# Edge source lists streamed from DRAM through an eight-round SBUF shelf, replacing the fully resident int16 list

A Trainium2 kernel in raw Bass, reviewed for correctness before it was run.

## The reference

~~~python
import numpy as np
import jax
import jax.numpy as jnp
def _softmax(x, axis=-1):
    return jax.nn.softmax(x, axis=axis)
def _gelu(x):
    return jax.nn.gelu(x, approximate=True)
def _silu(x):
    return jax.nn.silu(x)
def _sigmoid(x):
    return jax.nn.sigmoid(x)
def _layernorm(x, axis=-1, eps=1e-05):
    m = jnp.mean(x, axis=axis, keepdims=True)
    v = jnp.var(x, axis=axis, keepdims=True)
    return (x - m) / jnp.sqrt(v + eps)
def _scatter_add(tgt, idx, src, axis=0):
    return tgt.at[idx].add(src)
def _segment_sum(src, seg, n):
    return jax.ops.segment_sum(src, seg, n)
kernel_name = 'mk_gps_d1_gnn_r8_6ba634'
def setup_inputs(seed: int=0):
    np.random.seed(seed)
    _w = jnp.asarray
    def _rec_inputs():
        import jax
        import jax.numpy as jnp
        _gk = jax.random.key(seed)
        x = -0.0003713 + 1 * jax.random.normal(jax.random.fold_in(_gk, 1), (6250, 256), jnp.float32)
        src = jax.random.randint(jax.random.fold_in(_gk, 2), (200000,), 0, 6250, jnp.int32)
        dst = jnp.minimum((6250 * jax.random.uniform(jax.random.fold_in(_gk, 3), (200000,)) ** 2.0).astype(jnp.int32), 49999)
        _o = jnp.argsort(dst, stable=True)
        src = src[_o]
        dst = dst[_o]
        return (x, src, dst)
    x, src, dst = _rec_inputs()
    def _L0_gnn_setup():
        import jax, jax.numpy as jnp
        import numpy as np
        N_NODES = 6250
        D = 256
        N_EDGES = 37500
        key = jax.random.key(seed)
        ks = jax.random.split(key, 6)
        s = 1.0 / np.sqrt(D)
        x = jax.random.normal(ks[0], (N_NODES, D), dtype=jnp.float32)
        edge_index = jax.random.randint(ks[1], (2, N_EDGES), 0, N_NODES, dtype=jnp.int64)
        W_l = jax.random.normal(ks[2], (D, D), dtype=jnp.float32) * s
        b_l = jnp.zeros((D,), dtype=jnp.float32)
        W_r = jax.random.normal(ks[3], (D, D), dtype=jnp.float32) * s
        W_ln = jax.random.normal(ks[4], (D, D), dtype=jnp.float32) * s
        return {'x': x, 'edge_index': edge_index, 'W_l': W_l, 'b_l': b_l, 'W_r': W_r, 'W_ln': W_ln}
    _L0_gnn_all = _L0_gnn_setup()
    _L0_gnn_in = {k: v for k, v in _L0_gnn_all.items() if k in ('W_l', 'b_l', 'W_r', 'W_ln')}
    del _L0_gnn_all
    def _L0_mix_setup():
        import jax, jax.numpy as jnp
        import numpy as np
        MIDC = 256
        HEADS = 8
        HEADC = MIDC // HEADS
        EPS = 1e-05
        def _ln(x, gamma, beta):
            mu = jnp.mean(x, axis=-1, keepdims=True)
            var = jnp.var(x, axis=-1, keepdims=True)
            return (x - mu) * jax.lax.rsqrt(var + EPS) * gamma + beta
        key = jax.random.key(seed)
        ks = jax.random.split(key, 8)
        B, HW, C = (8, 512, MIDC)
        s = 1.0 / np.sqrt(C)
        return {'x': jax.random.normal(ks[0], (B, HW, C), jnp.float32), 'w_qkv': jax.random.normal(ks[1], (C, 3 * C), jnp.float32) * s, 'b_qkv': jnp.zeros((3 * C,), jnp.float32), 'kln_g': jnp.ones((HEADC,), jnp.float32), 'kln_b': jnp.zeros((HEADC,), jnp.float32), 'vln_g': jnp.ones((HEADC,), jnp.float32), 'vln_b': jnp.zeros((HEADC,), jnp.float32), 'w1': jax.random.normal(ks[2], (C, C), jnp.float32) * s, 'b1': jnp.zeros((C,), jnp.float32), 'w2': jax.random.normal(ks[3], (C, C), jnp.float32) * s, 'b2': jnp.zeros((C,), jnp.float32)}
    _L0_mix_all = _L0_mix_setup()
    _L0_mix_in = {k: v for k, v in _L0_mix_all.items() if k in ('w_qkv', 'b_qkv', 'kln_g', 'kln_b', 'vln_g', 'vln_b', 'w1', 'b1', 'w2', 'b2')}
    del _L0_mix_all
    def _L0_ffn_setup():
        import jax, jax.numpy as jnp
        import numpy as np
        B, S, D, F, E, K = (8, 256, 256, 1024, 8, 2)
        key = jax.random.key(seed)
        ks = jax.random.split(key, 10)
        s = 0.02
        return {'x': jax.random.normal(ks[0], (B, S, D), dtype=jnp.float32), 'Wr': jax.random.normal(ks[1], (D, E), dtype=jnp.float32) * s, 'W1s': jax.random.normal(ks[2], (D, F), dtype=jnp.float32) * s, 'b1s': jnp.zeros((F,), dtype=jnp.float32), 'W2s': jax.random.normal(ks[3], (F, D), dtype=jnp.float32) * s, 'b2s': jnp.zeros((D,), dtype=jnp.float32), 'W1p': jax.random.normal(ks[4], (E, D, F), dtype=jnp.float32) * s, 'b1p': jnp.zeros((E, F), dtype=jnp.float32), 'W2p': jax.random.normal(ks[5], (E, F, D), dtype=jnp.float32) * s, 'b2p': jnp.zeros((E, D), dtype=jnp.float32)}
    _L0_ffn_all = _L0_ffn_setup()
    _L0_ffn_in = {k: v for k, v in _L0_ffn_all.items() if k in ('Wr', 'W1s', 'b1s', 'W2s', 'b2s', 'W1p', 'b1p', 'W2p', 'b2p')}
    del _L0_ffn_all
    return {'x': x, 'src': src, 'dst': dst, 'L0_gnn_W_l': _L0_gnn_in['W_l'], 'L0_gnn_b_l': _L0_gnn_in['b_l'], 'L0_gnn_W_r': _L0_gnn_in['W_r'], 'L0_gnn_W_ln': _L0_gnn_in['W_ln'], 'L0_mix_w_qkv': _L0_mix_in['w_qkv'], 'L0_mix_b_qkv': _L0_mix_in['b_qkv'], 'L0_mix_kln_g': _L0_mix_in['kln_g'], 'L0_mix_kln_b': _L0_mix_in['kln_b'], 'L0_mix_vln_g': _L0_mix_in['vln_g'], 'L0_mix_vln_b': _L0_mix_in['vln_b'], 'L0_mix_w1': _L0_mix_in['w1'], 'L0_mix_b1': _L0_mix_in['b1'], 'L0_mix_w2': _L0_mix_in['w2'], 'L0_mix_b2': _L0_mix_in['b2'], 'L0_ffn_Wr': _L0_ffn_in['Wr'], 'L0_ffn_W1s': _L0_ffn_in['W1s'], 'L0_ffn_b1s': _L0_ffn_in['b1s'], 'L0_ffn_W2s': _L0_ffn_in['W2s'], 'L0_ffn_b2s': _L0_ffn_in['b2s'], 'L0_ffn_W1p': _L0_ffn_in['W1p'], 'L0_ffn_b1p': _L0_ffn_in['b1p'], 'L0_ffn_W2p': _L0_ffn_in['W2p'], 'L0_ffn_b2p': _L0_ffn_in['b2p']}
def reference(x, src, dst, L0_gnn_W_l, L0_gnn_b_l, L0_gnn_W_r, L0_gnn_W_ln, L0_mix_w_qkv, L0_mix_b_qkv, L0_mix_kln_g, L0_mix_kln_b, L0_mix_vln_g, L0_mix_vln_b, L0_mix_w1, L0_mix_b1, L0_mix_w2, L0_mix_b2, L0_ffn_Wr, L0_ffn_W1s, L0_ffn_b1s, L0_ffn_W2s, L0_ffn_b2s, L0_ffn_W1p, L0_ffn_b1p, L0_ffn_W2p, L0_ffn_b2p):
    import jax
    import jax.numpy as jnp
    def _L0_gnn_ref(x, edge_index, W_l, b_l, W_r, W_ln):
        import jax, jax.numpy as jnp
        import numpy as np
        N_NODES = 6250
        D = 256
        N_EDGES = 37500
        n = x.shape[0]
        src = edge_index[0]
        dst = edge_index[1]
        msg_sum = jax.ops.segment_sum(x[src], dst, num_segments=n)
        cnt = jax.ops.segment_sum(jnp.ones_like(dst, dtype=x.dtype), dst, num_segments=n)
        mean = msg_sum / jnp.maximum(cnt, 1.0)[:, None]
        sage = mean @ W_l.T + b_l + x @ W_r.T
        out = jax.nn.relu(sage)
        out = out @ W_ln.T
        out = out + x
        return jax.nn.relu(out)
    def _L0_mix_ref(x, w_qkv, b_qkv, kln_g, kln_b, vln_g, vln_b, w1, b1, w2, b2):
        import jax, jax.numpy as jnp
        import numpy as np
        MIDC = 256
        HEADS = 8
        HEADC = MIDC // HEADS
        EPS = 1e-05
        def _ln(x, gamma, beta):
            mu = jnp.mean(x, axis=-1, keepdims=True)
            var = jnp.var(x, axis=-1, keepdims=True)
            return (x - mu) * jax.lax.rsqrt(var + EPS) * gamma + beta
        B, HW, C = x.shape
        bias = x
        qkv = (x @ w_qkv + b_qkv).reshape(B, HW, HEADS, 3 * HEADC)
        qkv = qkv.transpose(0, 2, 1, 3)
        q, k, v = jnp.split(qkv, 3, axis=-1)
        k = _ln(k, kln_g, kln_b)
        v = _ln(v, vln_g, vln_b)
        kv = jnp.einsum('bhnd,bhne->bhde', k, v) / HW
        out = jnp.einsum('bhnd,bhde->bhne', q, kv)
        out = out.transpose(0, 2, 1, 3).reshape(B, HW, C)
        ret = out + bias
        h = jax.nn.gelu(ret @ w1 + b1, approximate=False)
        return h @ w2 + b2 + bias
    def _L0_ffn_ref(x, Wr, W1s, b1s, W2s, b2s, W1p, b1p, W2p, b2p):
        import jax, jax.numpy as jnp
        import numpy as np
        B, S, D, F, E, K = (8, 256, 256, 1024, 8, 2)
        gelu = lambda t: jax.nn.gelu(t, approximate=False)
        shared = gelu(x @ W1s + b1s) @ W2s + b2s
        rw = jax.nn.softmax(x @ Wr, axis=-1)
        topw, topi = jax.lax.top_k(rw, K)
        topw = topw / jnp.sum(topw, axis=-1, keepdims=True)
        mask = jnp.sum(jax.nn.one_hot(topi, E, dtype=topw.dtype) * topw[..., None], axis=-2)
        h = gelu(jnp.einsum('bsd,edf->bsef', x, W1p) + b1p)
        priv = jnp.einsum('bsef,efd->bsed', h, W2p) + b2p
        routed = jnp.einsum('bsed,bse->bsd', priv, mask)
        return shared + routed
    edge_index = jnp.stack([src, dst])
    xn = _layernorm(x, axis=-1)
    x = x + _L0_gnn_ref(xn, edge_index, L0_gnn_W_l, L0_gnn_b_l, L0_gnn_W_r, L0_gnn_W_ln) + _L0_mix_ref(xn[None], L0_mix_w_qkv, L0_mix_b_qkv, L0_mix_kln_g, L0_mix_kln_b, L0_mix_vln_g, L0_mix_vln_b, L0_mix_w1, L0_mix_b1, L0_mix_w2, L0_mix_b2)[0]
    x = x + _L0_ffn_ref(_layernorm(x, axis=-1)[None], L0_ffn_Wr, L0_ffn_W1s, L0_ffn_b1s, L0_ffn_W2s, L0_ffn_b2s, L0_ffn_W1p, L0_ffn_b1p, L0_ffn_W2p, L0_ffn_b2p)[0]
    return x
_drawn_inputs = setup_inputs
def setup_inputs(seed=0):
    import zlib
    import numpy as np
    out = dict(_drawn_inputs(seed))
    spreads = {'L0_gnn_b_l': (0.0, 0.393),
     'L0_mix_b_qkv': (0.0, 0.322),
     'L0_mix_kln_g': (1.0, 0.6),
     'L0_mix_kln_b': (0.0, 0.534),
     'L0_mix_vln_g': (1.0, 0.6),
     'L0_mix_vln_b': (0.0, 0.479),
     'L0_mix_b1': (0.0, 0.318),
     'L0_mix_b2': (0.0, 0.1),
     'L0_ffn_b1s': (0.0, 0.665),
     'L0_ffn_b2s': (0.0, 0.1),
     'L0_ffn_b1p': (0.0, 0.8),
     'L0_ffn_b2p': (0.0, 0.299)}
    factors = {}
    for name, (base, spread) in spreads.items():
        noise = np.random.default_rng([zlib.crc32(name.encode()), seed]).standard_normal(out[name].shape)
        drawn = base * np.exp(spread * noise) if base else spread * noise
        out[name] = jnp.asarray(drawn.astype(out[name].dtype))
    for name, factor in factors.items():
        out[name] = (out[name] * factor).astype(out[name].dtype)
    return out
~~~

## The kernel before

This version passed the check below.

Parts that the change does not touch are left out, as marked.

~~~python
import concourse.bass as bass
from concourse import mybir
from contextlib import ExitStack
F32 = mybir.dt.float32
I16 = mybir.dt.int16
I32 = mybir.dt.int32
U32 = mybir.dt.uint32
ALU = mybir.AluOpType
ACT = mybir.ActivationFunctionType
AX = mybir.AxisListType.X
RMAX = bass.bass_isa.ReduceOp.max
IND = bass.IndirectOffsetOnAxis
ds = bass.ds
P = 128
NODES, D = 6250, 256
EDGES = 200000
NT = -(-NODES // P)
NP = NT * P
KD = D // P
U = 6
RING = 4
KT = 7
KI = -(-NT // KT)
NKV = NT
SLOT = ((0, 1), (2, 3), (4, 5), (6,))
assert KI * KT == NT
NI = -(-EDGES // (P * U * RING))
NG = NI * RING
PADG = (NG * U * P - EDGES) // (U * P)
assert PADG < RING
TURN = RING * U
HEADS, HC = 8, 32
NH2 = 2 * HEADS
F = 1024
KF = F // P
E, TOPK = 8, 2
AHEAD = 2
PADROWS = NP + P
AREA = NP + P
SLOTS = E * AREA + P
BOTH = 2 * P
LAG = -(-(E * (BOTH - 1) + 1) // (TOPK * P))
PICK = LAG + 1
FIRST = PICK + 1
TILES = NT - 1
HOLD = TILES - 1
GO = HOLD + 3
CLOSE = GO + 1
BLANK = CLOSE + 1
OPEN = BLANK + 1
SINGLE = OPEN + 1
PAIRS = GO - FIRST
REST = TILES * TOPK - 2 * PAIRS
EACH = 4
STEPS = -(-((REST * P + E * (P - 1)) // P) // EACH) * EACH
TOTAL = SINGLE + STEPS // EACH
assert TOTAL < 64
LIST = 32
assert STEPS + AHEAD <= LIST
EPS = 1e-5
XCH = 7
EXT_AT = 1
BY_ACT = 4
RW = D + 2
WIN = 32
Q = U // 2
QW = Q * WIN
PARTS = [(2 * j, 2 * j + 1) for j in range(Q)]
BEYOND = 64
class Plan:
# ... lines 71 to 100 left out
    def behind(self):
        return self.eng.snap(self.q, min_val=1, max_val=NT)
    def part(self):
        return self.eng.snap(self.i, min_val=0, max_val=STEPS // EACH - 1)
    def start(self, marks):
# ... lines 106 to 129 left out
FIRSTS = ((0, HOLD), (GO, GO + 1))
SECONDS = ((1, HOLD + 1), (CLOSE, CLOSE + 1))
PAIRING = ((FIRST, GO),)
PICKING = ((PICK, GO - 1),)
ADDING = ((FIRST + 1, GO + 1),)
SPREADING = ((2, HOLD + 2), (OPEN, OPEN + 1))
# ... lines 136 to 160 left out
def gps_layer(nc, x, idx, dst, wl, bl, wr, wln, wkv, bkv, wq, bq, kvg, kvb, w1, b1, w2, b2, wrt,
# ... lines 162 to 164 left out
    with ctx:
        def sb(name, shape, dt=F32):
            return ctx.enter_context(nc.sbuf_tensor(name, shape, dt))
        def pb(name, shape):
            return ctx.enter_context(nc.psum_tensor(name, shape, F32))
        def sem(name):
            return ctx.enter_context(nc.semaphore(name))
        xn_d = nc.dram_tensor("xn_d", [NKV * P, D], F32, kind="Internal").ap()
        slot_d = nc.dram_tensor("slot_d", [SLOTS, RW], F32, kind="Internal").ap()
# ... lines 174 to 205 left out
        ring = [region[:, NT * D + b * U * RW:][:, 0:U * RW].rearrange("p (u d) -> p u d", d=RW) for b in range(RING)]
        at = 0
        w1p_s, w2p_s = [], []
        for h in range(2):
            w1p_s.append(region[:, at:at + KD * F].rearrange("p (k f) -> p k f", f=F))
            w2p_s.append(region[:, at + KD * F:at + 2 * KD * F].rearrange("p (j d) -> p j d", d=D))
            at += 2 * KD * F
        hid2_s = region[:, at:at + 2 * F].rearrange("p (j t) -> p j t", t=BOTH)
        at += 2 * F
        b2p_s = region[:, at:at + E * D].rearrange("p (e d) -> p e d", d=D)
        b1p_s = region[:, at + E * D:at + E * (D + KF)].rearrange("p (e j) -> p e j", j=KF)
        assert at + E * (D + KF) <= NT * D
        late = sb("late", [P, NT * RW])
        agg_s = late[:, :].rearrange("p (t d) -> p t d", d=RW)
        dst_s = sb("dst_s", [P, (NG + 2) * U], I16)
        row_s = sb("row_s", [P, (NG + 2) * U], mybir.dt.uint8)
        node_s = sb("node_s", [P, NG + 2])
        upper_s = sb("upper_s", [P, NG + 2])
        lower_s = sb("lower_s", [P, 2])
        idx_s = sb("idx_s", [P, RING, U], I32)
        list_s = sb("list_s", [P, (NI + 1) * TURN], I16)
        onehot = sb("onehot", [P, U, P])
        winhot = sb("winhot", [P, 2, U, WIN])
        placehot = sb("placehot", [P, 2, P])
        part_s = sb("part_s", [P, RW])
        NS = NG + 2
        span_s = sb("span_s", [1, 2 * NS], I32)
        word_s = sb("word_s", [1, 3, NI + 1], I32)
        hot_flat = onehot[:, :, :].rearrange("p a b -> p (a b)")
        tile_i = hot_flat[:, 0:2 * NS].bitcast(I32)
        xg_s = [late[:, (1 + h) * RW:][:, 0:RW] for h in range(2)]
        yg_s = [late[:, (3 + k) * RW:][:, 0:D] for k in range(EACH)]
        gb2_s = [late[:, (3 + EACH + h) * RW:][:, 0:D] for h in range(2)]
        tick_s = [late[0:1, (5 + EACH) * RW + h * KF:][:, 0:KF] for h in range(4)]
        pad_s = late[:, (6 + EACH) * RW:(7 + EACH) * RW]
        stok_s = [sb(f"stok_s{k}", [P, 1], I32) for k in range(EACH)]
        gate_s = [sb(f"gate_s{h}", [P, 1]) for h in range(2)]
        rows2_s = sb("rows2_s", [P, 2, RW])
        xfp_s = sb("xfp_s", [P, TOPK, RW])
        yg2_s = wkv_s[:, 0, :].rearrange("p (h d) -> p h d", d=D)
        xgt_s = wkv_s[:, 1, :].rearrange("p (k t) -> p k t", t=BOTH)
        stok2_s = sb("stok2_s", [P, 2], I32)
        next2_s = sb("next2_s", [P, 2], I32)
        gate2_s = sb("gate2_s", [P, 2])
# ... lines 250 to 309 left out
        OWN = (2, 3, 0, 1)
# ... lines 311 to 322 left out
                 p_h[0][:, :, :].rearrange("p a b -> p (a b)"), p_h[1][:, :, :].rearrange("p a b -> p (a b)"))[i % 4]
                for i in range(NT)]
        p_win, p_place = p_agg0[0:QW, 0:RW], p_agg1[:, 0:RW]
        p_mix, p_gnn = (p_a[:, i:i + 2, :].rearrange("p a b -> p (a b)") for i in (0, 2))
        HALF = KF // 2
        up_bank = (p_h[0], p_h[1], p_a)
        h_wide = [up_bank[j // 2 % 3][:, j % 2 * 2:j % 2 * 2 + 2, :].rearrange("p a b -> p (a b)") for j in range(KF)]
        h_one = [p_h[j // HALF][:, j % HALF, :] for j in range(KF)]
        y_bank = (p_y[:, 0, :], p_mix)
        own_bank = (p_y[:, 0, :], p_agg1[:, 0:D])
        WIDE, SEVERAL = 2 ** RING, 4 ** RING
        names = """wts wlate const dstin xin0 xin1 xin2 xin3 xin4 xin5 xin6 xn nrm xna xnst aggz ext extr span own_dve
            idxin idx oneh pass_ part placed added xoneh xpass rel wup
            wk wkc kvt kvtc proj kvn sq ssq ve sd kvp kvs kvc kvcs kvm at atc bqk bqc m1 c1
            xr xnr mean tm tc sage mix1 relu g1 mix2 x2 ve2 sd2 xf xfp txf xfc lg h gl y o ost
            mx ex sel cnt pos pay sc padi tab
            pick taken rows rin rb dt dtc dh dgl dy dyg dw1 dw2
            bp w1p0 w1p1 w2p0 w2p1 pads tok0 tok1 bias0 bias1 xg0 xg1 yt ytc yh ygl yy yg0 yg1 yg2 yg3 scat
            lu0 lu1 lu2 lu3 ld0 ld1 ld2 ld3 lh lgl ly lacc""".split()
        S = {n: sem(f"s_{n}") for n in names}
        s_row = [sem(f"s_row{b}") for b in range(RING)]
        block = ctx.enter_context(nc.Block())
        def rows(ap, t, n=P):
            return ap[ds(t * n, n), :]
        def at_group(it, b):
            return it * -RING + (RING * NI + 1 - b)
        def rounds(it, b):
            return it if b < PADG else it + 1
        def at_tile(p):
            return p * -1 + (NT - 1)
        loads = [(id_s[:, :], ident), (valid_s[:, :], valid), (iota_s[:, :], iota), (tcol_s[:, :], tcol),
                 (wkv_s[:, :, :], wkv), (bkv_s[:, :], bkv)]
        loads_late = [(triu_s[:, :], triu), (eoff_s[:, :], eoff), (wl_s[:, :, :], wl),
                      (wr_s[:, :, :], wr), (wln_s[:, :, :], wln), (bl_s[:, :], bl),
                      (wq_s[:, :, :], wq), (bq_s[:, :], bq), (kvg_s[:, :], kvg),
                      (kvb_s[:, :], kvb), (w1_s[:, :, :], w1), (b1_s[:, :], b1), (w2_s[:, :, :], w2),
                      (b2_s[:, :], b2), (wrt_s[:, :, :], wrt), (b1s_s[:, :], b1s),
                      (b2s_s[:, :], b2s), (hmask_s[:, :, :], hmask)]
        for i, of in enumerate((kvg, kvb)):
            for r in range(P // HC):
                loads_late.append((kcol_s[r * HC:(r + 1) * HC, i:i + 1], of[0:1, 0:HC].rearrange("o d -> d o")))
        WLATE = 16 * len(loads_late)
        WTS = 16 * len(loads)
        @block.sync
        def _(sp):
            for c in range(NT // XCH):
                sp.dma_start(x_s[:, c * XCH:(c + 1) * XCH, :],
                             x[c * XCH * P:(c + 1) * XCH * P, :].rearrange("(t p) d -> p t d", p=P)
                             ).then_inc(S[f"xin{c}"], 16)
                if c == EXT_AT:
                    sp.dma_start(dst32_s, dst).then_inc(S["dstin"], 16)
            sp.dma_start(list_s[:, :], idx).then_inc(S["idxin"], 16)
            for to, of in loads:
                sp.dma_start(to, of).then_inc(S["wts"], 16)
            sp.wait_ge(S["const"], 3)
            sp.dma_start(out[NP:NP + P // 2, :], zero_s[0:P // 2, :]).then_inc(S["ost"], 16)
            sp.wait_ge(S["xnst"], 16 * (NT // XCH))
            for to, of in loads_late:
                sp.dma_start(to, of).then_inc(S["wlate"], 16)
            sp.wait_ge(S["span"], 2)
            sp.wait_ge(S["rel"], 1)
            sp.dma_start(w1s_s[:, :, :], w1s).then_inc(S["wup"], 16)
            sp.dma_start(w2s_s[:, :, :], w2s).then_inc(S["wup"], 16)
            sp.wait_ge(S["kvt"], NT)
            sp.dma_start(b1p_s, b1p.rearrange("e p j -> p e j")).then_inc(S["bp"], 16)
            sp.dma_start(b2p_s, b2p.unsqueeze(0).to_broadcast([P, E, D])).then_inc(S["bp"], 16)
            e_r, o_r, picks = (sp.alloc_register(n) for n in ("expert", "first_row", "picks"))
            for r in (e_r, o_r, picks):
                sp.reg_mov(r, 0)
            plan = Plan(sp, first=FIRSTS, second=SECONDS, pick=PICKING)
            def look_up_pick():
                sp.reg_add(picks, picks, 1)
                sp.wait_ge(S["const"], 3)
                sp.wait_ge(S["pick"], picks)
                sp.reg_mov(e_r, sp.value_load(pick_s[0:1, 0:1], min_val=0, max_val=E - 1))
                sp.reg_mov(o_r, sp.value_load(pick_s[0:1, 1:2], min_val=0, max_val=SLOTS - BOTH))
                sp.sem_inc(S["taken"], 1)
            def load_pair():
                e = sp.snap(e_r, min_val=0, max_val=E - 1)
                o = sp.snap(o_r, min_val=0, max_val=SLOTS - BOTH)
                d = sp.snap(picks, min_val=1, max_val=PAIRS)
                sp.wait_ge(S["const"], 3)
                sp.wait_ge(S["rin"], d)
                sp.wait_ge(S["dt"], d)
                sp.wait_ge(S["sc"], 32 * d + 32 * (PICK - 1))
                sp.dma_start(rows2_s[:, :, :], slot_d[ds(o, BOTH), :].rearrange("(h p) w -> p h w", p=P)
                             ).then_inc(S["rows"], 16)
                sp.wait_ge(S["dh"], d * KF)
                sp.dma_start(w1p_s[0], w1p[ds(e, 1), :, :].squeeze(0).rearrange("(k p) f -> p k f", p=P)
# ... lines 412 to 415 left out
            def node(it):
                p, q = plan.tile(), plan.behind()
                with plan.during("first"):
                    sp.wait_ge(S["x2"], p + 1)
                    sp.dma_start(xr_s[:, :], rows(x, at_tile(p))).then_inc(S["xr"], 16)
                    sp.dma_start(xnr_s[:, :], rows(xn_d, at_tile(p))).then_inc(S["xnr"], 16)
                with plan.during("pick"):
                    look_up_pick()
                    load_pair()
                with plan.during("second"):
                    sp.wait_ge(S["o"], q + 1)
                    sp.dma_start(rows(out, q * -1 + NT), o_s[:, :]).then_inc(S["ost"], 16)
                with plan.opening():
                    opening()
# ... lines 430 to 490 left out
            def step(it):
                with plan.singles():
                    i = plan.part()
                    for k in range(EACH):
                        single(i, k)
                with sp.Else():
                    node(it)
            sp.wait_ge(S["c1"], 1)
            word = Word(sp, word_s[0:1, 0, :], WIDE * (TOTAL + 1) - 1)
            word.look_up(KI)
            with sp.Fori(KI, NI) as it:
                plan.look(word.now() >> RING)
                word.look_up(it + 1)
                step(it)
                plan.after()
            with plan.rest():
                with plan.left():
                    step(None)
                    plan.advance()
            for h in range(2):
                sp.wait_ge(S[f"w1p{h}"], 16 * (STEPS // 2 + 1))
                sp.wait_ge(S[f"w2p{h}"], 16 * (STEPS // 2 + 1))
                sp.wait_ge(S[f"xg{h}"], 16 * (STEPS // 2 + 1))
            sp.wait_ge(S["yh"], STEPS * KF + HALF)
            sp.wait_ge(S["yy"], STEPS)
            for e in (2, 3):
# ... lines 517 to 528 left out
        def _(pool):
# ... lines 530 to 535 left out
                last = nc.gpsimd.memset(ring[b][:, :, D:RW], 1.0)
            last.then_inc(S["const"], 1)
            pool.wait_ge(S["const"], 3)
            for i in (2, 3):
                pool.dma_start(out[NP + i * P // 4:NP + (i + 1) * P // 4, :], zero_s[0:P // 4, :]
                               ).then_inc(S["scat"], 16)
                pool.dma_start(slot_d[SLOTS - P + i:SLOTS - P + i + 1, 0:D], zero_s[0:1, :]).then_inc(S["sc"], 16)
            pool.wait_ge(S["ext"], 1)
            nc.gpsimd.partition_all_reduce(extr_s[:, :], ext_s[:, :], P, RMAX).then_inc(S["extr"], 1)
            pool.wait_ge(S["xnst"], 16 * (NT // XCH))
            group = pool.alloc_register("group")
            pool.reg_mov(group, 2 + PADG)
            def gather_edges(b):
                pool.wait_ge(S["const"], 3)
                pool.wait_ge(S["idx"], group)
                pool.wait_ge(S["pass_"], group)
                for u in range(U):
                    pool.indirect_dma_start(
                        out=ring[b][:, u, 0:D], out_offset=None, in_=xn_d,
                        in_offset=IND(ap=idx_s[:, b, u:u + 1], axis=0)).then_inc(s_row[b], 16)
                pool.reg_add(group, group, 1)
            for b in range(PADG, RING):
                gather_edges(b)
            with pool.Fori(1, KI) as it:
                for b in range(RING):
                    gather_edges(b)
            spread = pool.alloc_register("spread")
            def scatter_slots():
                pool.reg_add(spread, spread, 1)
# ... lines 565 to 569 left out
            def add_pair(h):
                pool.wait_ge(S["const"], 3)
                pool.wait_ge(S["dyg"], pairs)
                pool.wait_ge(S["scat"], added)
                pool.wait_ge(S["ost"], stored)
                pool.indirect_dma_start(out=out, out_offset=IND(ap=stok2_s[:, h:h + 1], axis=0),
                                        in_=yg2_s[:, h, :], in_offset=None, compute_op=ALU.add).then_inc(S["scat"], 16)
            def add_single(k):
                pool.wait_ge(S["const"], 3)
                pool.wait_ge(S[f"yg{k}"], units)
                pool.wait_ge(S["scat"], added)
                pool.wait_ge(S["ost"], 16 * (TILES + 1))
                pool.indirect_dma_start(out=out, out_offset=IND(ap=stok_s[k][:, 0:1], axis=0),
# ... lines 583 to 631 left out
        def _(act):
# ... lines 633 to 683 left out
            plan = Plan(act, first=FIRSTS, second=SECONDS, pair=PAIRING, pick=PICKING)
            def pair(at, between):
                act.reg_add(pairs, pairs, 1)
                k = act.snap(pairs, min_val=1, max_val=PAIRS)
# ... lines 688 to 695 left out
            def copy_pair():
                act.wait_ge(S["dt"], act.snap(pairs, min_val=0, max_val=PAIRS - 1) + 2)
                nc.scalar.activation(xgt_s[:, :, :].rearrange("p k t -> p (k t)"), p_t[:, :, :].rearrange("p a b -> p (a b)"),
                                     ACT.Copy).then_inc(S["dtc"], 1)
# ... lines 700 to 738 left out
            def node(it):
                p, q = plan.tile(), plan.behind()
# ... lines 741 to 814 left out
        def _(dve):
            V = nc.vector
# ... lines 817 to 819 left out
            def layer_norm(c):
# ... lines 821 to 826 left out
                own.step(i)
                V.tensor_scalar(ve_s[:, 0:XCH], mv_s[:, :, 1:2].squeeze(2), EPS, None, ALU.add).then_inc(S["ve"], 1)
                dve.wait_ge(S["sd"], c + 1)
                own.step(V.reciprocal(rs_s[:, 0:XCH], sd_s[:, 0:XCH]))
                V.scalar_tensor_tensor(out=nb_s[:, :], in0=mv_s[:, :, 0:1].squeeze(2), scalar=-1.0, in1=rs_s[:, 0:XCH],
                                       op0=ALU.mult, op1=ALU.mult).then_inc(S["nrm"], 1)
                for j in range(BY_ACT, XCH):
# ... lines 834 to 837 left out
            paired = by_group.rearrange("p g (j r) -> p g j r", r=2)
            def extents():
                dve.wait_ge(S["dstin"], 16)
                def pads_first(to):
                    V.tensor_copy(to[:, 0:2 * U], dst32_s[:, NG * U:])
                    return V.tensor_copy(to[:, 2 * U:], dst32_s[:, 0:NG * U])
                own.step(pads_first(dst_s))
                most, least = (ext_s[:, i * Q * NS:(i + 1) * Q * NS].rearrange("p (g j) -> p g j", j=Q) for i in range(2))
                for to, op in ((most, ALU.max), (least, ALU.min)):
                    last = V.tensor_reduce(to, paired, AX, op)
                own.step(last)
                V.tensor_scalar(ext_s[:, Q * NS:], ext_s[:, Q * NS:], -1.0, None, ALU.mult).then_inc(S["ext"], 1)
            dve.wait_ge(S["idxin"], 16)
            V.tensor_copy(idx_s[:, :, :].rearrange("p b u -> p (b u)"), list_s[:, 0:TURN]).then_inc(S["idx"], RING + 1)
            for c in range(NT // XCH):
                layer_norm(c)
                if c == EXT_AT:
                    extents()
            dve.wait_ge(S["wts"], WTS)
            dve.wait_ge(S["extr"], 1)
            most, neg = (extr_s[:, i * Q * NS:(i + 1) * Q * NS].rearrange("p (g j) -> p g j", j=Q) for i in range(2))
            V.tensor_reduce(gmax_s, most, AX, ALU.max)
            V.tensor_reduce(gneg_s, neg, AX, ALU.max)
            own.step(V.tensor_tensor(span4_s, most, neg, ALU.add))
            V.tensor_copy(tile_i[:, 0:NS], gmax_s)
            V.tensor_scalar(tile_i[:, NS:], gneg_s, -1.0, None, ALU.mult)
            own.step(V.tensor_reduce(wide_s, span4_s, AX, ALU.max))
            V.tensor_scalar(span_s[0:1, :], tile_i[0:1, :], 7, None, ALU.arith_shift_right).then_inc(S["span"], 1)
            dve.sem_inc(S["added"], 1)
            dve.sem_inc(S["part"], 1)
            own.step(V.tensor_tensor(flag_s, gmax_s, gneg_s, ALU.add))
            own.step(V.tensor_scalar(flag_s, flag_s, float(P), None, ALU.is_ge))
# ... lines 870 to 932 left out
            def window(g, b):
                V.tensor_tensor(winhot[:, b % 2, :, :], row_s[:, ds(g * U, U)].unsqueeze(2).to_broadcast([P, U, WIN]),
                                iota_s[:, 0:WIN].unsqueeze(1).to_broadcast([P, U, WIN]), ALU.is_equal)
                V.tensor_scalar(placehot[0:QW, b % 2, :], iota_s[0:QW, :], node_s[0:QW, ds(g, 1)], None, ALU.is_equal
                                ).then_inc(S["oneh"], 1)
            def add(t):
                a = agg_s[:, ds(t, 1), :]
# ... lines 940 to 951 left out
            def extra(g, hi):
                lo = dve.value_load(span_s[0:1, ds(g + NS, 1)], min_val=0, max_val=NT - 1)
                with dve.Fori(lo, dve.snap(hi + 1)) as t:
                    t = dve.snap(t, min_val=0, max_val=NT - 1)
                    hot(g, t).then_inc(S["xoneh"], 1)
                    dve.wait_ge(S["const"], 3)
                    dve.wait_ge(S["xpass"], xq)
                    own.step(add(t))
                    dve.reg_add(xq, xq, 1)
# ... lines 961 to 972 left out
                dve.reg_mov(wide, (edges[2] >> (b - 1)) & 1)
                with dve.If_eq(wide, 1):
                    extra(g, edges[4][b])
            def rest_later(edges):
                dve.reg_mov(wide0, (edges[2] >> (RING - 1)) & 1)
            def enter_edges(edges):
                finish(edges, -1)
                state(edges, 1)
                narrow(edges, 1)
                with dve.If_eq(wide0, 1):
                    extra(at_group(edges[0], 0), edges[4][0])
                keep_part(edges, 0)
                next_rows(edges[0] + 1, 0)
            def keep_part(edges, b):
                dve.wait_ge(S["const"], 3)
                dve.wait_ge(S["pass_"], RING * edges[0] + b + RING + 1)
                V.tensor_copy(part_s[0:QW, :], p_win).then_inc(S["part"], 1)
            def next_rows(at, b):
                V.tensor_copy(idx_s[:, b, :], list_s[:, ds(at * TURN + b * U, U)]).then_inc(S["idx"], 1)
            def finish(edges, b):
                it, _, bits, tiles, last = edges
                tile = last[b] if b >= 0 else dve.snap(tail_r, min_val=0, max_val=NT - 1)
                g = RING * it + b
                mixed = at_group(it, b)
                def ready():
                    dve.wait_ge(S["const"], 3)
                    dve.wait_ge(S["placed"], g + 1)
                    dve.wait_ge(S["added"], g + 1)
                with dve.If_eq(several[b % 2], 0):
                    ready()
                    add(tile).then_inc(S["added"], 1)
                with dve.Else():
                    ready()
                    a = agg_s[:, ds(tile, 1), :].squeeze(1)
                    V.scalar_tensor_tensor(out=a, in0=p_place, scalar=upper_s[:, ds(mixed, 1)], in1=a,
                                           op0=ALU.mult, op1=ALU.add)
                    own.step(V.tensor_scalar(lower_s[:, 0:1], upper_s[:, ds(mixed, 1)], -1.0, 1.0, ALU.mult, ALU.add))
                    t = dve.snap(tile - 1).with_bounds(min_val=0, max_val=NT - 1)
                    a = agg_s[:, ds(t, 1), :].squeeze(1)
                    V.scalar_tensor_tensor(out=a, in0=p_place, scalar=lower_s[:, 0:1], in1=a,
                                           op0=ALU.mult, op1=ALU.add).then_inc(S["added"], 1)
            def null_weights():
                dve.wait_ge(S["wk"], 1)
# ... lines 1016 to 1045 left out
            def kv_iteration(it):
                edges = begin(it)
                state(edges, 1)
                for b in range(RING):
                    keep_part(edges, b)
                    next_rows(it + 1, b)
                    for j in SLOT[b]:
                        m = KT * it + j
                        if m:
                            scale(m - 1)
                        squares(m)
                        if j == SLOT[b][0] and (it, b) != (KI - 1, RING - 1):
                            finish(edges, b)
                            if b == RING - 2:
                                look_up(it + 1)
                            if b < RING - 1:
                                state(edges, b + 2)
                            narrow(edges, b + 2)
                    if (it, b) != (KI - 1, RING - 1):
                        prepare_rest(edges, b + 1)
                rest_later(edges)
            null_weights()
            for it in range(KI):
                kv_iteration(it)
            scale(NT - 1)
            own.step(V.tensor_scalar(base_s[:, :], iota_s[:, 0:E], float(AREA), None, ALU.mult))
            pend, best, onef, cur, rows_f, was = (pickf_s[:, i, :] for i in range(6))
            own.step(V.tensor_copy(cur, base_s[0:1, :]), True)
            pairs, picks, e_next, e_now = (dve.alloc_register(n) for n in ("pairs", "picks", "expert_next", "expert_now"))
            for r, v in ((pairs, 0), (picks, 0), (e_next, 0), (e_now, 0)):
                dve.reg_mov(r, v)
            plan = Plan(dve, first=FIRSTS, second=SECONDS, pair=PAIRING, pick=PICKING)
            def pair_in():
                dve.reg_add(pairs, pairs, 1)
                dve.reg_mov(e_now, e_next)
                k = dve.snap(pairs, min_val=1, max_val=PAIRS)
                dve.wait_ge(S["const"], 3)
                dve.wait_ge(S["rows"], 16 * k)
                dve.wait_ge(S["dyg"], k)
                V.tensor_copy(next2_s[:, :], rows2_s[:, :, D:D + 1].squeeze(2).bitcast(I32))
                own.step(V.tensor_copy(gate2_s[:, :], rows2_s[:, :, D + 1:RW].squeeze(2)))
                dve.sem_inc(S["rin"], 1)
            def next_bias():
                e = dve.snap(e_next, min_val=0, max_val=E - 1)
                dve.wait_ge(S["const"], 3)
                dve.wait_ge(S["bp"], 32)
                V.tensor_copy(b1_h[0][:, :], b1p_s[:, ds(e, 1), :].squeeze(1)).then_inc(S["rb"], 1)
            def pick():
                dve.reg_add(picks, picks, 1)
# ... lines 1095 to 1156 left out
            at = p_t[:, :, :].rearrange("p (c a) b -> p c (a b)", c=KD)
            dve.wait_ge(S["at"], 1)
            for c, a in enumerate((mean_s, t1_s)):
                o = 1 - c
# ... lines 1161 to 1166 left out
            def mean(p, edges):
                t = at_tile(p)
                dve.wait_ge(S["added"], NG + 1 if edges is None else RING * edges[0] + 1)
                own.step(V.tensor_scalar(c_s[:, 0:1], agg_s[:, ds(t, 1), D:D + 1].squeeze(1), 1.0, None, ALU.max))
                own.step(V.reciprocal(c_s[:, 1:2], c_s[:, 0:1]))
# ... lines 1172 to 1261 left out
            def rows_in(h, s, n, free, count):
# ... lines 1263 to 1267 left out
                own.step(V.tensor_scalar(gb2_s[h], b2p_s[:, ds(e, 1), :].squeeze(1), gate_s[h][:, :], None, ALU.mult),
                         True)
                V.tensor_copy(b1_h[h][:, :], b1p_s[:, ds(e, 1), :].squeeze(1)).then_inc(S[f"bias{h}"], 1)
            def opening():
                padding()
# ... lines 1273 to 1276 left out
            def single(k):
# ... lines 1278 to 1281 left out
                dve.wait_ge(S["scat"], 32 * (PAIRS + 1) - 16 * (EACH - 1) + 16 * s)
                V.tensor_copy(stok_s[k][:, :], xg_s[h][:, D:D + 1].bitcast(I32)).then_inc(S[f"tok{h}"], 1)
                dve.wait_ge(S["const"], 3)
                dve.wait_ge(S["yy"], s + 1)
                V.scalar_tensor_tensor(out=yg_s[k], in0=y_bank[h], scalar=gate_s[h][:, :], in1=gb2_s[h],
                                       op0=ALU.mult, op1=ALU.add).then_inc(S[f"yg{k}"], 1)
            def begin_node(edges):
                with plan.during("first"):
                    mean(plan.tile(), edges)
# ... lines 1291 to 1302 left out
            def finish_node():
                with plan.during("first"):
                    gnn_mix(plan.tile())
                with plan.during("second"):
                    shared_out(plan.behind())
                with plan.during("first"):
                    normalise(plan.tile())
# ... lines 1310 to 1396 left out
        def _(pe):
# ... lines 1398 to 1420 left out
            def aggregate(edges, b):
# ... lines 1422 to 1426 left out
                with pe.If_eq(wide, 1):
                    hi = pe.value_load(span_s[0:1, ds(at_group(it, b), 1)], min_val=0, max_val=NT - 1)
                    lo = pe.value_load(span_s[0:1, ds(at_group(it, b) + NS, 1)], min_val=0, max_val=NT - 1)
                    with pe.Fori(lo, pe.snap(hi + 1)):
                        pe.wait_ge(S["const"], 3)
                        pe.wait_ge(S["added"], g + 1)
                        pe.wait_ge(S["xoneh"], xq)
                        sums(b).then_inc(S["xpass"], 1)
                        pe.reg_add(xq, xq, 1)
                pe.wait_ge(S["oneh"], g + 1)
                pe.wait_ge(S["part"], g + 1)
                window_sums(b).then_inc(S["pass_"], 1)
                if b == 0:
                    word.look_up(it + 1)
            def place(edges, b):
                g = RING * edges[0] + b
                pe.wait_ge(S["part"], g + 2)
                pe.wait_ge(S["added"], g + 1)
                mm(p_place, placehot[0:QW, b % 2, :], part_s[0:QW, :], start=True, stop=True).then_inc(S["placed"], 1)
            def transpose(to, of):
                return nc.tensor.transpose(to, of, id_s[:, :])
            def turn_x(m):
# ... lines 1449 to 1501 left out
            for c in range(KD):
                m = mm(p_t[:, 2 * c:2 * c + 2, :].rearrange("p a b -> p (a b)"), kv_s[:, c, :], wq_s[:, c, :],
                       start=True, stop=True)
            m.then_inc(S["at"], 1)
            for c in range(KD):
                m = mm(p_h[1][:, 0, c:c + 1], kv_s[:, c, :], bq_s[:, c:c + 1], start=True, stop=True)
# ... lines 1508 to 1529 left out
            pe.wait_ge(S["c1"], 1)
            pe.wait_ge(S["wup"], 32)
            def transpose_xf(p):
                pe.wait_ge(S["xf"], p)
# ... lines 1534 to 1589 left out
            def pair_rows():
                t = pe.snap(turned, min_val=1, max_val=NT)
                pe.wait_ge(S["rows"], 16 * pair_no() + 16)
                pe.wait_ge(S["tc"], t)
                for h in range(2):
# ... lines 1595 to 1626 left out
            def node(edges):
                p, q = plan.tile(), plan.behind()
# ... lines 1629 to 1666 left out
                with plan.during("second"):
                    pe.wait_ge(S["o"], q)
                    pe.wait_ge(S["dyg"], pe.snap(pairs, min_val=0, max_val=PAIRS) + 1)
                    shared_down(q, 0)
                    shared_down(q, 1)
# ... lines 1672 to 1707 left out
            def single(i, k):
# ... lines 1709 to 1712 left out
                for j in range(HALF, KF):
                    up(s, h, j)
                pe.wait_ge(S[f"yg{(k + 2) % EACH}"], i + (2 if k >= 2 else 1))
                pe.wait_ge(S[f"w2p{h}"], 16 * n + 16)
                for j in range(KF):
# ... lines 1718 to 1772 left out
            for m in range(E + 1):
                for j in range(HALF, KF):
                    own_up_product(m, j)
                if m == 0:
                    pe.wait_ge(S["added"], NG + 1)
                if m >= 2:
                    pe.wait_ge(S["lacc"], m - 1)
# ... lines 1780 to 1787 left out
_WEIGHTS = ["wl", "bl", "wr", "wln", "wkv", "bkv", "wq", "bq", "kvg", "kvb", "w1", "b1", "w2", "b2", "wrt",
            "w1s", "b1s", "w2s", "b2s", "w1p", "b1p", "w2p", "b2p"]
_CONSTS = ["ident", "triu", "valid", "iota", "tcol", "eoff", "hmask", "slot0"]
def kernel(**inputs):
    import numpy as np
    import concourse.bacc as bacc
    from concourse.bass_utils import run_bass_kernel_spmd as run
    v = {k: np.asarray(a) for k, a in inputs.items()}
    def by_rows(w):
        return w.reshape(w.shape[0] // P, P, -1).transpose(1, 0, 2)
    def column(b):
        return b.reshape(-1, P).T
    def wide(b):
        return np.broadcast_to(b.reshape(1, -1), (P, b.size))
    qkv = v["L0_mix_w_qkv"].reshape(D, HEADS, 3, HC)
    bqkv = v["L0_mix_b_qkv"].reshape(HEADS, 3, HC)
    x = np.zeros((NP, D), np.float32)
    x[:NODES] = v["x"]
    src = np.zeros(NG * U * P, np.int16)
    src[:EDGES] = v["src"]
    dst = np.full((NG + 2) * U * P, NP - 1, np.int32)
    dst[:EDGES] = v["dst"]
    slot0 = np.zeros((SLOTS, 2), np.int32)
    slot0[:, 0] = NP + np.arange(SLOTS) % P
    a = {
        "x": x,
        "idx": np.concatenate([src.reshape(NI, RING, U, P)[::-1, ::-1].reshape(NG * U, P).T, np.zeros((P, TURN), np.int16)], 1),
        "dst": dst.reshape((NG + 2) * U, P).T,
        "wl": by_rows(v["L0_gnn_W_l"].T), "bl": column(v["L0_gnn_b_l"]),
        "wr": by_rows(v["L0_gnn_W_r"].T), "wln": by_rows(v["L0_gnn_W_ln"].T),
        "wkv": by_rows(np.concatenate([qkv[:, :, 1].reshape(D, D), qkv[:, :, 2].reshape(D, D)], 1)),
        "bkv": np.concatenate([bqkv[:, 1].reshape(1, D), bqkv[:, 2].reshape(1, D)], 1),
        "wq": by_rows(qkv[:, :, 0].reshape(D, D).T), "bq": column(bqkv[:, 0].reshape(D)),
        "kvg": wide(np.concatenate([v["L0_mix_kln_g"], v["L0_mix_vln_g"]])),
        "kvb": wide(np.concatenate([v["L0_mix_kln_b"], v["L0_mix_vln_b"]])),
        "w1": by_rows(v["L0_mix_w1"]), "b1": column(v["L0_mix_b1"]),
        "w2": by_rows(v["L0_mix_w2"]), "b2": wide(v["L0_mix_b2"]),
        "wrt": by_rows(v["L0_ffn_Wr"]),
        "w1s": by_rows(v["L0_ffn_W1s"]), "b1s": column(v["L0_ffn_b1s"]),
        "w2s": by_rows(v["L0_ffn_W2s"]), "b2s": wide(v["L0_ffn_b2s"]),
        "w1p": v["L0_ffn_W1p"], "b1p": v["L0_ffn_b1p"].reshape(E, KF, P).transpose(0, 2, 1),
        "w2p": v["L0_ffn_W2p"], "b2p": v["L0_ffn_b2p"],
        "ident": np.eye(P, dtype=np.float32),
        "triu": np.triu(np.ones((P, P), np.float32), 1),
        "valid": (np.arange(NKV * P).reshape(NKV, P).T < NODES).astype(np.float32),
        "iota": np.broadcast_to(np.arange(P, dtype=np.float32), (P, P)),
        "tcol": np.concatenate([np.broadcast_to(P * np.arange(NT, dtype=np.float32), (P, NT)),
                                np.arange(P, dtype=np.float32)[:, None]], 1),
        "eoff": np.broadcast_to(NP * np.arange(E, dtype=np.float32), (P, E)),
# ... lines 1837 to 1841 left out
    for name in ["x", "idx", "dst"] + _WEIGHTS + _CONSTS:
        arr = np.ascontiguousarray(a[name])
        arrays[f"in_{name}"] = arr
        args[name] = nc.dram_tensor(f"in_{name}", arr.shape, mybir.dt.from_np(arr.dtype), kind="ExternalInput").ap()
    out = nc.dram_tensor("out_rows", (PADROWS, D), F32, kind="ExternalOutput").ap()
# ... lines 1847 to 1850 left out
~~~

## The change

The change frees SBUF by no longer keeping the whole edge source list resident as int16. Lists now sit in DRAM as int32, one `[P, U]` block per group, and an eight-round circular shelf `lists_s` holds the coming rounds. The sync engine loads round 0 straight into `idx_s`, fills seven shelves at the start, and then in every round refills the shelf just consumed with the list eight rounds ahead. The vector engine still copies each group from the shelf into `idx_s` for the gathers, now with no dtype conversion.

~~~diff
--- before.py
+++ after.py
@@ -27,9 +27,9 @@
 NI = -(-EDGES // (P * U * RING))
 NG = NI * RING
 PADG = (NG * U * P - EDGES) // (U * P)
 assert PADG < RING
-TURN = RING * U
+SHELF = 8
 HEADS, HC = 8, 32
 NH2 = 2 * HEADS
 F = 1024
 KF = F // P
@@ -222,9 +222,9 @@
         node_s = sb("node_s", [P, NG + 2])
         upper_s = sb("upper_s", [P, NG + 2])
         lower_s = sb("lower_s", [P, 2])
         idx_s = sb("idx_s", [P, RING, U], I32)
-        list_s = sb("list_s", [P, (NI + 1) * TURN], I16)
+        lists_s = sb("lists_s", [P, SHELF * RING, U], I32)
         onehot = sb("onehot", [P, U, P])
         winhot = sb("winhot", [P, 2, U, WIN])
         placehot = sb("placehot", [P, 2, P])
         part_s = sb("part_s", [P, RW])
@@ -331,9 +331,9 @@
         y_bank = (p_y[:, 0, :], p_mix)
         own_bank = (p_y[:, 0, :], p_agg1[:, 0:D])
         WIDE, SEVERAL = 2 ** RING, 4 ** RING
         names = """wts wlate const dstin xin0 xin1 xin2 xin3 xin4 xin5 xin6 xn nrm xna xnst aggz ext extr span own_dve
-            idxin idx oneh pass_ part placed added xoneh xpass rel wup
+            idxin lists idx oneh pass_ part placed added xoneh xpass rel wup
             wk wkc kvt kvtc proj kvn sq ssq ve sd kvp kvs kvc kvcs kvm at atc bqk bqc m1 c1
             xr xnr mean tm tc sage mix1 relu g1 mix2 x2 ve2 sd2 xf xfp txf xfc lg h gl y o ost
             mx ex sel cnt pos pay sc padi tab
             pick taken rows rin rb dt dtc dh dgl dy dyg dw1 dw2
@@ -347,8 +347,16 @@
         def at_group(it, b):
             return it * -RING + (RING * NI + 1 - b)
         def rounds(it, b):
             return it if b < PADG else it + 1
+        def shelf_of(it):
+            return (it * -1 + (NI - 1 + SHELF)) & (SHELF - 1)
+        SPANS = [[1, 1]]
+        for it in range(2, SHELF):
+            if shelf_of(it) + 1 == shelf_of(it - 1):
+                SPANS[-1][1] = it
+            else:
+                SPANS.append([it, it])
         def at_tile(p):
             return p * -1 + (NT - 1)
         loads = [(id_s[:, :], ident), (valid_s[:, :], valid), (iota_s[:, :], iota), (tcol_s[:, :], tcol),
                  (wkv_s[:, :, :], wkv), (bkv_s[:, :], bkv)]
@@ -370,9 +378,29 @@
                              x[c * XCH * P:(c + 1) * XCH * P, :].rearrange("(t p) d -> p t d", p=P)
                              ).then_inc(S[f"xin{c}"], 16)
                 if c == EXT_AT:
                     sp.dma_start(dst32_s, dst).then_inc(S["dstin"], 16)
-            sp.dma_start(list_s[:, :], idx).then_inc(S["idxin"], 16)
+            def first_lists():
+                for b in range(RING):
+                    sp.dma_start(idx_s[:, b, :], idx[RING * NI - 1 - b:RING * NI - b, :, :].squeeze(0)
+                                 ).then_inc(S["idxin"], 16)
+                for near, far in SPANS:
+                    rows, to = NI - 1 - far, shelf_of(far)
+                    n = RING * (far - near + 1)
+                    sp.dma_start(lists_s[:, RING * to:RING * to + n, :], idx[RING * rows:RING * rows + n, :, :].rearrange("g p u -> p g u")
+                                 ).then_inc(S["lists"], 16)
+            row_r, shelf_r = sp.alloc_register("list_rows"), sp.alloc_register("shelf")
+            def next_lists(it):
+                rev = it * -1 + (NI - 1)
+                sp.reg_mov(shelf_r, sp.snap((rev & (SHELF - 1)) * RING))
+                ahead = it * -1 + (NI - 1 - SHELF)
+                sp.reg_mov(row_r, sp.snap((ahead - ((ahead + 63) >> 6) * ahead) * RING))
+                sp.wait_ge(S["idx"], it * RING + (RING + 1))
+                sp.wait_ge(S["lists"], it * 16 + 16 * len(SPANS))
+                sp.dma_start(lists_s[:, ds(sp.snap(shelf_r, min_val=0, max_val=(SHELF - 1) * RING), RING), :],
+                             idx[ds(sp.snap(row_r, min_val=0, max_val=RING * (NI - 1)), RING), :, :].rearrange("g p u -> p g u")
+                             ).then_inc(S["lists"], 16)
+            first_lists()
             for to, of in loads:
                 sp.dma_start(to, of).then_inc(S["wts"], 16)
             sp.wait_ge(S["const"], 3)
             sp.dma_start(out[NP:NP + P // 2, :], zero_s[0:P // 2, :]).then_inc(S["ost"], 16)
@@ -382,8 +410,10 @@
             sp.wait_ge(S["span"], 2)
             sp.wait_ge(S["rel"], 1)
             sp.dma_start(w1s_s[:, :, :], w1s).then_inc(S["wup"], 16)
             sp.dma_start(w2s_s[:, :, :], w2s).then_inc(S["wup"], 16)
+            with sp.Fori(0, KI) as it:
+                next_lists(it)
             sp.wait_ge(S["kvt"], NT)
             sp.dma_start(b1p_s, b1p.rearrange("e p j -> p e j")).then_inc(S["bp"], 16)
             sp.dma_start(b2p_s, b2p.unsqueeze(0).to_broadcast([P, E, D])).then_inc(S["bp"], 16)
             e_r, o_r, picks = (sp.alloc_register(n) for n in ("expert", "first_row", "picks"))
@@ -500,8 +530,9 @@
             word.look_up(KI)
             with sp.Fori(KI, NI) as it:
                 plan.look(word.now() >> RING)
                 word.look_up(it + 1)
+                next_lists(it)
                 step(it)
                 plan.after()
             with plan.rest():
                 with plan.left():
@@ -544,8 +575,10 @@
             nc.gpsimd.partition_all_reduce(extr_s[:, :], ext_s[:, :], P, RMAX).then_inc(S["extr"], 1)
             pool.wait_ge(S["xnst"], 16 * (NT // XCH))
             group = pool.alloc_register("group")
             pool.reg_mov(group, 2 + PADG)
+            pool.sem_inc(S["idx"], RING + 1)
+            pool.wait_ge(S["idxin"], 16 * RING)
             def gather_edges(b):
                 pool.wait_ge(S["const"], 3)
                 pool.wait_ge(S["idx"], group)
                 pool.wait_ge(S["pass_"], group)
@@ -846,10 +879,8 @@
                 for to, op in ((most, ALU.max), (least, ALU.min)):
                     last = V.tensor_reduce(to, paired, AX, op)
                 own.step(last)
                 V.tensor_scalar(ext_s[:, Q * NS:], ext_s[:, Q * NS:], -1.0, None, ALU.mult).then_inc(S["ext"], 1)
-            dve.wait_ge(S["idxin"], 16)
-            V.tensor_copy(idx_s[:, :, :].rearrange("p b u -> p (b u)"), list_s[:, 0:TURN]).then_inc(S["idx"], RING + 1)
             for c in range(NT // XCH):
                 layer_norm(c)
                 if c == EXT_AT:
                     extents()
@@ -981,15 +1012,20 @@
                 narrow(edges, 1)
                 with dve.If_eq(wide0, 1):
                     extra(at_group(edges[0], 0), edges[4][0])
                 keep_part(edges, 0)
+                dve.wait_ge(S["lists"], edges[0] * 16 + 16 * (len(SPANS) + 2 - SHELF))
                 next_rows(edges[0] + 1, 0)
             def keep_part(edges, b):
                 dve.wait_ge(S["const"], 3)
                 dve.wait_ge(S["pass_"], RING * edges[0] + b + RING + 1)
                 V.tensor_copy(part_s[0:QW, :], p_win).then_inc(S["part"], 1)
-            def next_rows(at, b):
-                V.tensor_copy(idx_s[:, b, :], list_s[:, ds(at * TURN + b * U, U)]).then_inc(S["idx"], 1)
+            def next_rows(it, b):
+                if isinstance(it, int):
+                    at = shelf_of(it) * RING
+                else:
+                    at = dve.snap(shelf_of(it) * RING).with_bounds(min_val=0, max_val=(SHELF - 1) * RING)
+                V.tensor_copy(idx_s[:, b, :], lists_s[:, ds(at + (RING - 1 - b), 1), :].squeeze(1)).then_inc(S["idx"], 1)
             def finish(edges, b):
                 it, _, bits, tiles, last = edges
                 tile = last[b] if b >= 0 else dve.snap(tail_r, min_val=0, max_val=NT - 1)
                 g = RING * it + b
@@ -1063,8 +1099,9 @@
                             narrow(edges, b + 2)
                     if (it, b) != (KI - 1, RING - 1):
                         prepare_rest(edges, b + 1)
                 rest_later(edges)
+            dve.wait_ge(S["lists"], 16 * len(SPANS))
             null_weights()
             for it in range(KI):
                 kv_iteration(it)
             scale(NT - 1)
@@ -1802,17 +1839,17 @@
     qkv = v["L0_mix_w_qkv"].reshape(D, HEADS, 3, HC)
     bqkv = v["L0_mix_b_qkv"].reshape(HEADS, 3, HC)
     x = np.zeros((NP, D), np.float32)
     x[:NODES] = v["x"]
-    src = np.zeros(NG * U * P, np.int16)
+    src = np.zeros((NG + RING) * U * P, np.int32)
     src[:EDGES] = v["src"]
     dst = np.full((NG + 2) * U * P, NP - 1, np.int32)
     dst[:EDGES] = v["dst"]
     slot0 = np.zeros((SLOTS, 2), np.int32)
     slot0[:, 0] = NP + np.arange(SLOTS) % P
     a = {
         "x": x,
-        "idx": np.concatenate([src.reshape(NI, RING, U, P)[::-1, ::-1].reshape(NG * U, P).T, np.zeros((P, TURN), np.int16)], 1),
+        "idx": src.reshape(NG + RING, U, P).transpose(0, 2, 1),
         "dst": dst.reshape((NG + 2) * U, P).T,
         "wl": by_rows(v["L0_gnn_W_l"].T), "bl": column(v["L0_gnn_b_l"]),
         "wr": by_rows(v["L0_gnn_W_r"].T), "wln": by_rows(v["L0_gnn_W_ln"].T),
         "wkv": by_rows(np.concatenate([qkv[:, :, 1].reshape(D, D), qkv[:, :, 2].reshape(D, D)], 1)),
~~~

## The check

The check is the build for the chip, then a run in the instruction-level simulator with its race detector on. The run must end, and the outputs must be finite and agree with the reference within bounds. The ways it can end:

A. it passes
B. a data race: two accesses to the same memory (SBUF, PSUM or DRAM) that nothing orders, a PSUM bank conflict among them
C. a semaphore race: a wait that different increments can meet, or an increment or clear that is not ordered with a wait and can change what the wait sees
D. deadlock or hang: instructions wait on each other for ever, whether the build finds the cycle, the simulator stops, or the run times out
E. NaN or inf turns up in an output or on the way
F. wrong values: finite, but they differ from the reference by more than the check allows
G. a read of memory that was never written or still holds another tile's data, or an access out of bounds
H. the build refuses the kernel: no space, an operand or instruction that the hardware rules do not allow, or a check of the builder such as low-precision accumulation
I. the chip stops the program with an error

## The review, before the run

The numbers are NI = 66, NG = 264, PADG = 3, KI = 7 and SHELF = 8. `shelf_of(it)` is (73 - it) & 7, so rounds 1 to 8 map to shelves 0, 7, 6, 5, 4, 3, 2, 1. SPANS is [[1,1],[2,7]], with length 2.

**Layout: safe.** Round `it`, slot b is group 4(65-it)+3-b in both versions. `idx[RING * NI - 1 - b]` gives round 0. The second span copies groups 232..255 to rows 8..31, and `at + (RING - 1 - b)` undoes the group order.

**Shelf reuse: safe.** `next_lists(it)` overwrites the shelf of round `it` after `sp.wait_ge(S["idx"], it * RING + (RING + 1))`. The count is 5 from pool plus 4 per copied round, so all four copies of round `it` have finished. Shelf 1 starts empty, and trip 0 fills it with round 8.

**`lists` counts: safe.** After `next_lists(j)` the count is 16(j+3). Reading round it+1 needs j = it-7, which is 16(it-4), and that equals the wait in `enter_edges`. SP waits for its previous refill before issuing another, so increments from two refills never mix. The seven kv iterations use only rounds 1..7, covered by the wait for 32.

**`idx` counts: probably safe.** Pool and DVE now both increment `idx`, unordered for the first copies. Pool's own five precede its waits, and SP's wait for 5 cannot be met by DVE's first three alone.

**Deadlock: none found.** SP's new wait in round `it` needs only DVE's copies from round it-1.

**Clamp of the refill row: wrong.** `ahead = it * -1 + (NI - 1 - SHELF)` is 57 - it, and the row wanted is max(ahead, 0). The code computes `ahead - ((ahead + 63) >> 6) * ahead`. For ahead = 57, 120 >> 6 is 1, so the result is 0. The same holds for every ahead from 1 to 57.

For ahead = -1, 62 >> 6 is 0, so the result is -1 and the row is -4. The expression is therefore min(ahead, 0). Rounds 8 to 64 all get the sources of groups 0..3. From it = 58 the DMA starts at rows -4 to -32 of `idx`, against the declared `min_val=0`. If the run gets that far, it stops on an out-of-bounds access or ends with wrong neighbour means.

**First write of `idx_s`: unordered.** Before the change DVE filled `idx_s` itself after waiting `idxin`. Now SP DMAs write it, and only pool waits: `pool.wait_ge(S["idxin"], 16 * RING)`. DVE writes the same bytes in `next_rows(1, b)` during kv iteration 0.

For b = 3 there is a chain: `idxin`, then gather, then `s_row[3]`, then the window sum, then `pass_`. For b = 0, 1, 2 the groups are padding: `rounds(0, b)` is 0 and pool gathers nothing, so this chain through the gather is absent.

DVE's waits on `lists` and `wts` concern other DMAs issued later by SP. The Trainium skill's DMA page says completion is not FIFO per issuing engine and that only the full semaphore count means all data landed. DVE's copy into `idx_s[:, 0, :]` is thus a write-after-write with no DVE wait on `idxin` ordering it, likely a race. It happens in round 0, long before the negative row. A detector that treats one queue as ordered would let it pass, and the clamp would then decide the outcome.

**Build.** The shapes fit. `lists_s` takes 768 bytes per partition, less than the list it replaces. The product of two runtime values and a few more registers carry a small risk.

The least trusted places are the `row_r` expression and the missing `idxin` wait on DVE. The clamp is wrong on plain arithmetic; the likely race comes earlier in time.

Chances: A 2, B 40, C 5, D 2, E 1, F 18, G 27, H 3, I 2.

Forecast: B

## The result

The version read memory that it had not written, or went out of bounds.

~~~text
OOBError: RegAP byte_offset=4294955008 out of bounds for memref in_idx with byte size max_offset=823296
~~~

## The repair

A later version passed the same check. Against the failing version:

~~~diff
--- before.py
+++ after.py
@@ -383,28 +383,29 @@
                 for b in range(RING):
                     sp.dma_start(idx_s[:, b, :], idx[RING * NI - 1 - b:RING * NI - b, :, :].squeeze(0)
                                  ).then_inc(S["idxin"], 16)
                 for near, far in SPANS:
                     rows, to = NI - 1 - far, shelf_of(far)
                     n = RING * (far - near + 1)
                     sp.dma_start(lists_s[:, RING * to:RING * to + n, :], idx[RING * rows:RING * rows + n, :, :].rearrange("g p u -> p g u")
                                  ).then_inc(S["lists"], 16)
             row_r, shelf_r = sp.alloc_register("list_rows"), sp.alloc_register("shelf")
+            sp.reg_mov(row_r, NI - 1 - SHELF)
             def next_lists(it):
                 rev = it * -1 + (NI - 1)
                 sp.reg_mov(shelf_r, sp.snap((rev & (SHELF - 1)) * RING))
-                ahead = it * -1 + (NI - 1 - SHELF)
-                sp.reg_mov(row_r, sp.snap((ahead - ((ahead + 63) >> 6) * ahead) * RING))
                 sp.wait_ge(S["idx"], it * RING + (RING + 1))
                 sp.wait_ge(S["lists"], it * 16 + 16 * len(SPANS))
                 sp.dma_start(lists_s[:, ds(sp.snap(shelf_r, min_val=0, max_val=(SHELF - 1) * RING), RING), :],
-                             idx[ds(sp.snap(row_r, min_val=0, max_val=RING * (NI - 1)), RING), :, :].rearrange("g p u -> p g u")
+                             idx[ds(sp.snap(row_r, min_val=0, max_val=NI - 1) * RING, RING), :, :].rearrange("g p u -> p g u")
                              ).then_inc(S["lists"], 16)
+                row = sp.snap(row_r, min_val=0, max_val=NI - 1)
+                sp.reg_mov(row_r, sp.snap(row - ((row + 63) >> 6)))
             first_lists()
             for to, of in loads:
                 sp.dma_start(to, of).then_inc(S["wts"], 16)
             sp.wait_ge(S["const"], 3)
             sp.dma_start(out[NP:NP + P // 2, :], zero_s[0:P // 2, :]).then_inc(S["ost"], 16)
             sp.wait_ge(S["xnst"], 16 * (NT // XCH))
             for to, of in loads_late:
                 sp.dma_start(to, of).then_inc(S["wlate"], 16)
             sp.wait_ge(S["span"], 2)
~~~

## Which parts matter

Each of these was run through the same check:

- only the part of the repair at lines 392 to 392 (from `def next_lists(it):`) of the failing version: read memory that it had not written, or went out of bounds, as before
- only the part of the repair at lines 395 to 396 (from `ahead = it * -1 + (NI - 1 - SHELF)`) of the failing version: was refused by the build ("ValueError: register read before any write: each register below is read on some control-flow path from the start of the program before any instruction writes it. Branch conditions are not evaluated, so a read that a runtime guard keeps from executing until after the first write counts too. For a register the compiler allocates, such a read returns whatever an earlier program left in the physical register it is assigned. /   engine SP: /     SP_list_rows: first read by instruction I-132 (RegisterMove) in block __fori_105_loop, emitted at kernel.py:398 in ")
- only the part of the repair at lines 400 to 402 (from `idx[ds(sp.snap(row_r, min_val=0, max_val=RING * (NI - 1)), RING), :, :`) of the failing version: read memory that it had not written, or went out of bounds, as before
- the repair without its part at lines 392 to 392 (from `def next_lists(it):`) of the failing version: was refused by the build ("ValueError: register read before any write: each register below is read on some control-flow path from the start of the program before any instruction writes it. Branch conditions are not evaluated, so a read that a runtime guard keeps from executing until after the first write counts too. For a register the compiler allocates, such a read returns whatever an earlier program left in the physical register it is assigned. /   engine SP: /     SP_list_rows: first read by instruction I-132 (RegisterMove) in block __fori_105_loop, emitted at kernel.py:398 in ")
- the repair without its part at lines 395 to 396 (from `ahead = it * -1 + (NI - 1 - SHELF)`) of the failing version: read memory that it had not written, or went out of bounds, as before
- the repair without its part at lines 400 to 402 (from `idx[ds(sp.snap(row_r, min_val=0, max_val=RING * (NI - 1)), RING), :, :`) of the failing version: gave wrong values ("output 0 (6250, 256): relative error 4.305e-02 (under 2e-2 is asked for); farthest at (3601, 49): -2.0221216678619385 for -0.5757361054420471")

## Why

**The fault.** The two lines that choose the DRAM row for a refill are:

`ahead = it * -1 + (NI - 1 - SHELF)`
`sp.reg_mov(row_r, sp.snap((ahead - ((ahead + 63) >> 6) * ahead) * RING))`

With NI = 66 and SHELF = 8, `ahead` is 57 - it. The refill needs max(ahead, 0): count down to 0, then stay at 0 once no rounds are left to fetch.

The factor `(ahead + 63) >> 6` is 1 for ahead from 1 to 57 and 0 for ahead from -8 to 0. The line subtracts factor times `ahead` from `ahead`. A positive value therefore becomes 0, and a negative value passes through unchanged. That is min(ahead, 0), the clamp on the wrong side.

**How the message comes about.** For it = 0 to 57 the row is 0, which is in bounds, so nothing is reported. At it = 58, the 52nd trip of `with sp.Fori(KI, NI) as it:` since KI is 7, `ahead` is -1 and the row is -4.

One block of `idx` is 128 × 6 int32 values, or 3072 bytes. Row -4 is byte -12288, and 2^32 - 12288 is 4294955008, the offset in the message. The stated limit of 823296 is 268 × 3072, the whole of `in_idx`.

The declared `min_val=0` on the snap of `row_r` did not hold the value at 0. It is a promise about the register and not a clamp.

**The silent half.** By the same arithmetic, the refills for rounds 8 to 64 all fetch groups 0 to 3, and only round 65 should have them. The run stopped before the outputs were compared, so it does not show this directly.

**The repair.** It keeps the row in `row_r` from call to call:

- `sp.reg_mov(row_r, NI - 1 - SHELF)` starts it at 57.
- The two faulty lines are removed.
- The DMA index multiplies the row by RING.
- `sp.reg_mov(row_r, sp.snap(row - ((row + 63) >> 6)))` subtracts 1 while the row is positive and 0 at 0.

The row is then 57 at it = 0, 0 at it = 57, and 0 for the rest. This cures both the address and the contents.

**What the partial runs show.**

- Every variant that kept the two faulty lines and built went out of bounds as before, because those lines overwrite `row_r` in each call.
- Removing them without the initial move was refused, since `row_r` was read before any write.
- The initial move plus the removal, without lines 400 to 402, ended the bounds error but gave wrong values. There `row_r` stays at 57 and is used unscaled, so every refill fetches groups 57 to 60.

The parts are needed together. The wrong-values run also shows that the check notices refills with wrong lists.

A smaller repair would keep the structure and use `((ahead + 63) >> 6) * ahead` alone, which is max(ahead, 0) over this range. Not run.

**Not settled.** The repair adds no wait on `idxin` for the vector engine, and the repaired version passes. The check therefore does not object to the vector engine's first copies into `idx_s` after the SP loads. Whether something in the program orders the two, or the detector treats the DMAs of one queue as ordered, is not shown.

## On a chip

Yes: by the code's arithmetic, rounds 8 to 64 would gather the sources of groups 0 to 3, so the neighbour means would be wrong whatever happens at the bounds. From it = 58 the DMA would also take an address outside `idx`; the Trainium skill's page on debugging hangs lists a DMA aborted on an invalid address as a common cause of a hang, but nothing shown tells what this address would do.

## The review in hindsight

The review found the cause exactly. It reduced the clamp to "min(ahead, 0)", put the first bad address at it = 58 and row -4, and named the out-of-bounds access, yet it forecast B.

The step that went wrong was ranking the `idx_s` write-after-write first because it "comes earlier in time". That needed nothing else in the program to order the two, and the detector to reject DMAs of one SP queue as unordered. The review assumed both, and itself noted that "A detector that treats one queue as ordered would let it pass". The failing run got past those copies to it = 58, and the repaired version passes with them unchanged.

The bad row needed no such assumption: `with sp.Fori(KI, NI) as it:` reaches 58 on every run that nothing stops earlier, and the arithmetic is on the page. A certain fault should have outweighed an earlier but conditional one.

The split of 27 for G and 18 for F was also loose. The negative row is used inside the loop, while wrong values can only be seen at the end, so an access check would fire first.

## What to carry to other kernels

When a branch-free clamp is built from shifts and products, evaluate it at one large positive value, at 0 and at -1, for the first and the last trip of the loop. A `min_val` on a snapped register did not clamp the value here, so the arithmetic itself must keep it in range. A clamp on the wrong side can fetch in-bounds but wrong data for most of the loop and go out of bounds only at the tail, so check the contents of the middle trips as well as the bounds of the last. When a certain fault and a conditional one are both found, give the certain one more weight even if it comes later.
